# Graph attention, linear attention and mixture-of-experts layer over 3750 nodes

A Trainium2 kernel in raw Bass, and a series of changes to it. Each change is traced through the code, then its result is given.

Each engine runs its own instruction stream, and counted semaphores order the streams; `hold` waits for a count that may depend on the loop index, and `Link` counts an engine's own instructions. One loop over 30 tiles of 125 nodes computes the per-relation features in `bank[0]` to `bank[3]` and accumulates the linear-attention sums in `bank[6 + c]`, with two slots in the `mk`, `ek`, `kt` and `vt` buffers. After an edge softmax by segmented scans, a loop of 147 steps gathers edge rows into a ring of three slots, sums them by one-hot matmuls into three PSUM banks, and has `add_step` add each bank to a row of `edge_sum` chosen at run time. A last loop over 10 groups of 375 nodes runs the router and eight experts. Semaphores such as `kvm`, `slot` and `agg_ev` are raised in advance by `sem_inc`, so that the first trips find their slots free.

## The inputs

The reference program's inputs, by name, type and shape:

~~~text
x: float32 [3750, 256]
src: int32 [60000]
dst: int32 [60000]
edge_type_8: int32 [60000]
L0_gnn_conv_weights: float32 [8, 4, 256, 64]
L0_gnn_attn_l: float32 [8, 4, 64]
L0_gnn_attn_r: float32 [8, 4, 64]
L0_gnn_h_bias: float32 [256]
L0_mix_Wq: float32 [256, 256]
L0_mix_Wk: float32 [256, 256]
L0_mix_Wv: float32 [256, 256]
L0_mix_Wm: float32 [256, 256]
L0_mix_W1: float32 [512, 512]
L0_mix_W2: float32 [512, 256]
L0_mix_g1: float32 [256]
L0_mix_b1: float32 [256]
L0_mix_g2: float32 [256]
L0_mix_b2: float32 [256]
L0_ffn_router_w: float32 [8, 256]
L0_ffn_w1: float32 [8, 256, 256]
L0_ffn_b1: float32 [8, 256]
L0_ffn_w2: float32 [8, 256, 256]
L0_ffn_b2: float32 [8, 256]
~~~

## The kernel

This version passes the check below. Parts that the changes do not touch are left out, as marked.

~~~python
from contextlib import ExitStack
import concourse.bass as bass
from concourse import mybir
ALU = mybir.AluOpType
ACT = mybir.ActivationFunctionType
AX = mybir.AxisListType.X
F32 = mybir.dt.float32
I32 = mybir.dt.int32
ds = bass.ds
N, D, R, H, E = 3750, 256, 8, 4, 60000
HD = D // H
RF = R * D
TN = 125
NT = N // TN
SJ = 3
SN = SJ * TN
NS = N // SN
GE, GJ = 512, 4
NG = -(-E // GE)
EP = NG * GE
EC = EP // 128
NSTEP = NG + NT - 1
NX = 8
KC = D // 128
AH = 32
LN_EPS, ATT_EPS = 1e-5, 1e-6
BIG = 1e38
W = D + H
U = 3
GC = 4
assert N % SN == 0 and EC % (2 * GC) == 0 and NSTEP % U == 0
class Link:
    def __init__(self, eng, sem):
        self.eng, self.sem, self.base, self.count = eng, sem, 0, 0
    def __call__(self, ins):
        ins.then_inc(self.sem, 1)
        self.count += 1
        return ins
    def wait(self):
        hold(self.eng, self.sem, self.base + self.count)
    def loop(self, trip, per):
        self.per, self.outer = per, self.count
        self.base, self.count = trip * per + self.count, 0
    def close(self, trips):
        assert self.count == self.per, (self.count, self.per)
        self.base, self.count = 0, self.outer + trips * self.per
def hold(eng, sem, value):
    eng.wait_ge(sem, value)
    if not isinstance(value, int):
        eng.nop(nofuse=True)
def build(nc, x, dst_ext, src_pad, type_pad, conv, attn_l, attn_r, h_bias, Wq, Wk, Wv, Wm, W1, W2,
          g1, b1, g2, b2, router, mw1, mb1, mw2, mb2, out, feat_t, l_t, r_t, rec_t):
    with ExitStack() as ctx:
        def sb(name, shape, dt=F32):
            return ctx.enter_context(nc.sbuf_tensor(name, shape, dt))
        def sem(name):
            return ctx.enter_context(nc.semaphore(name))
        psum = ctx.enter_context(nc.psum_tensor("psum", [128, 8, 512], F32))
# ... lines 59 to 108 left out
        arena_q = qt[:, :, :, :].rearrange("p a c n -> p (a c n)")
        mk, ek, kt = (arena_q[0:TN, n * 2 * D:(n + 1) * 2 * D].rearrange("p (u d) -> p u d", u=2) for n in range(3))
        vt = arena_q[0:TN, 6 * D:6 * D + 4 * 129].rearrange("p (u c n) -> p u c n", u=2, c=KC)
        onehot = arena_q[:, 0:U * GJ * TN].rearrange("p (u j n) -> p u j n", u=U, j=GJ)
# ... lines 113 to 125 left out
        thr = sb("thr", [NG, NT - 1])
        path_cmp = sb("path_cmp", [NG, 2, NSTEP])
        ones = sb("ones", [128, 128])
        path_f = sb("path_f", [128, 3, NSTEP])
        path_i = sb("path_i", [1, 2, NSTEP + 1], I32)
        rec_b = sb("rec_b", [128, U, GJ, 2 + H])
        dst_rel = sb("dst_rel", [128, U, GJ])
# ... lines 133 to 141 left out
        s = {k: sem("s_" + k) for k in (
            "x wts conv attn edges last moe1 consts dve act pool stats std xs tp lr_x xt lr lr_ev lr_out "
            "wlr f_xt f_kv f_pe01 f_pe f_act f_dve f_out stored kvm mk ek kt vt kv_ready q q_mn q_ex q_t nd msg m ms_var "
            "ms_sd ms tpm msT h1 h_act h2 h2_var h2_sd h2_done idx gath0 gath1 gath_use a_tail a_tp a_row a_tpb "
            "a_sub a_ex rec_out path_c path_p path_r rec_in0 rec_in1 rec_in2 row_in0 row_in1 row_in2 slot oh "
            "agg_ev rw_tp rw_ev x2_var x2_sd x2n x2tp x2T lg lg_x lg_ex cmb cmb_tp cmT bias bias_ev up hid down acc outd").split()}
        rec_in = [s["rec_in0"], s["rec_in1"], s["rec_in2"]]
        row_in = [s["row_in0"], s["row_in1"], s["row_in2"]]
# ... lines 150 to 161 left out
        WTS = 16 * 15
        def bcast(v, parts):
            return v.rearrange("(a n) -> a n", a=1).broadcast_to([parts, v.shape[0]])
        block = ctx.enter_context(nc.Block())
        @block.sync
        def _(sp):
# ... lines 168 to 214 left out
            sp.wait_ge(s["path_r"], 1)
            with sp.Fori(0, NSTEP // U) as i:
                for u in range(U):
                    hold(sp, s["oh"], U * i + u + 1)
# ... lines 219 to 225 left out
        def _(pool):
# ... lines 227 to 246 left out
            def ask(u, col):
                link(pool.tensor_copy(idx_st[:, u, 0, :], rec_idx[:, ds(col, GC)]))
                link(pool.tensor_copy(idx_st[:, u, 1, :], idx_r[:, ds(col, GC)]))
                link.wait()
                for n, rows in ((0, l_rows), (1, r_rows)):
                    for c in range(GC):
                        pool.indirect_dma_start(out=lr_ring[:, u, n, c, :], out_offset=None, in_=rows,
                                                in_offset=bass.IndirectOffsetOnAxis(ap=idx_st[:, u, n, c:c + 1], axis=0),
                                                ).then_inc(gath[u], 16)
            def take(u, col, times):
                hold(pool, gath[u], times * (2 * GC * 16))
                link(pool.tensor_tensor(logits[:, ds(col, GC), :], lr_ring[:, u, 0], lr_ring[:, u, 1], ALU.add))
                link.wait()
            turns = EC // (2 * GC)
            ask(0, 0)
            with pool.Fori(0, turns - 1) as i:
                link.loop(i, 6)
                ask(1, 2 * GC * i + GC)
                take(0, 2 * GC * i, i + 1)
                ask(0, 2 * GC * i + 2 * GC)
                take(1, 2 * GC * i + GC, i + 1)
            link.close(turns - 1)
            ask(1, (2 * turns - 1) * GC)
            take(0, (2 * turns - 2) * GC, turns)
            take(1, (2 * turns - 1) * GC, turns)
            pool.drain().then_inc(s["gath_use"], 1)
            pool.wait_ge(s["f_out"], 16 * NT)
            with pool.Fori(0, NSTEP // U) as i:
                for u in range(U):
                    hold(pool, rec_in[u], 16 * i + 16)
                    hold(pool, s["slot"], U * i + u + 1)
                    for j in range(GJ):
                        pool.indirect_dma_start(out=ring[:, u, j, 0:D], out_offset=None, in_=feat_rows,
                                                in_offset=bass.IndirectOffsetOnAxis(ap=rec_b[:, u, j, 0:1].bitcast(I32), axis=0),
                                                ).then_inc(row_in[u], 16)
        @block.scalar
        def _(act):
            act.wait_ge(s["stats"], 1)
            act.wait_ge(s["consts"], 1)
            act.activation(rstd[:, :, 0], mv[:, :, 1], ACT.Sqrt, bias=eps_t[0:TN, :]).then_inc(s["std"], 1)
            act.sem_inc(s["lr_x"], 2)
            with act.Fori(0, NT // 2) as i:
                for u in range(2):
                    t = 2 * i + u
                    hold(act, s["tp"], t + 3)
                    hold(act, s["lr"], t + 1)
                    v = bank[u][:, 0:256].rearrange("p (c n) -> p c n", c=KC)[:, :, 0:TN]
                    act.activation(xt[:, u], v, ACT.Copy).then_inc(s["xt"], 1)
                    act.activation(xnT[:, :, ds(t * TN, TN)], v, ACT.Copy).then_inc(s["lr_x"], 1)
            act.wait_ge(s["lr_x"], NT + 2)
            act.wait_ge(s["lr"], NT + 2)
            act.sem_inc(s["vt"], 2)
            act.sem_inc(s["f_act"], 1)
            with act.Fori(0, NT // 2) as i:
                for u in range(2):
                    t = 2 * i + u
                    hold(act, s["f_pe"], t + 1)
                    act.activation(xt[:, u], xnT[:, :, ds(t * TN, TN)], ACT.Copy).then_inc(s["f_xt"], 1)
                    hold(act, s["mk"], t + 1)
                    act.activation(ek[:, u, :], mk[:, u, :], ACT.Exp).then_inc(s["ek"], 1)
                    hold(act, s["kt"], t + 3)
                    hold(act, s["kvm"], t + 1)
                    act.activation(vt[:, u, :, 0:128], bank[4 + u][0:TN, D:2 * D].rearrange("p (c n) -> p c n", c=KC),
                                   ACT.Copy).then_inc(s["vt"], 1)
                    hold(act, s["f_pe01"], t + 1)
                    hold(act, s["stored"], t + 1)
                    act.activation(feat_s[:, u, 0:1024].rearrange("p (n w) -> p n w", n=2), psum[0:TN, 0:2, :],
                                   ACT.Copy).then_inc(s["f_act"], 1)
            act.wait_ge(s["lr_out"], 32)
            act.sem_inc(s["h_act"], 1)
            with act.Fori(0, NS) as k:
                hold(act, s["q_mn"], k + 1)
                act.activation(qt[:, 1], qt[:, 0], ACT.Exp).then_inc(s["q_ex"], 1)
                hold(act, s["ms_var"], k + 1)
                act.activation(sd2[:, :, 0], mv2[:, :, 1], ACT.Sqrt, bias=eps_t[0:TN, :]).then_inc(s["ms_sd"], 1)
                hold(act, s["tpm"], k + 1)
                for c in range(KC):
                    act.activation(msT[:, c, :], bank[6 + c][:, 0:SN], ACT.Identity, scale=colv[:, c:c + 1],
                                   bias=colv[:, KC + c:KC + c + 1]).then_inc(s["msT"], 1)
                hold(act, s["h1"], k + 1)
                act.activation(hT[:, :, :], psum[:, 0:4, 0:SN], ACT.Relu).then_inc(s["h_act"], 1)
                hold(act, s["h2_var"], k + 1)
                act.activation(sd2[:, :, 0], mv2[:, :, 1], ACT.Sqrt, bias=eps_t[0:TN, :]).then_inc(s["h2_sd"], 1)
            act.wait_ge(s["a_sub"], 1)
            act.activation(logits, run_max[:, :, :], ACT.Exp).then_inc(s["a_ex"], 1)
            act.sem_inc(s["hid"], 2)
            with act.Fori(0, NS) as k:
                hold(act, s["x2_var"], k + 1)
                act.activation(sd2[:, :, 0], mv2[:, :, 1], ACT.Sqrt, bias=eps_t[0:TN, :]).then_inc(s["x2_sd"], 1)
                hold(act, s["x2tp"], k + 1)
                act.activation(msT[:, :, :], psum[:, 0:2, 0:SN], ACT.Copy).then_inc(s["x2T"], 1)
                hold(act, s["lg_x"], k + 1)
                act.activation(lg_s[:, 1], lg_s[:, 0], ACT.Exp).then_inc(s["lg_ex"], 1)
                for e in range(NX):
                    hold(act, s["up"], NX * k + e + 1)
                    hold(act, s["down"], NX * k + e + 1)
                    h0 = (e % 2) * KC
                    for c in range(KC):
                        ins = act.activation(hT[:, h0 + c, :], bank[h0 + c][:, 0:SN], ACT.Gelu, bias=mb1_s[:, e, c:c + 1])
                    ins.then_inc(s["hid"], 1)
        @block.vector
        def _(dve):
            link = Link(dve, s["dve"])
            def layer_stats():
                link.wait()
                for j in range(SJ):
                    ins = dve.bn_aggr(mv2[:, j, :], st2[:, j, :])
                return ins
            dve.wait_ge(s["edges"], 16 * 5)
            link(dve.scalar_tensor_tensor(out=rec_idx, in0=src_a[:, :], scalar=float(R), in1=typ_a[:, :], op0=ALU.mult, op1=ALU.add))
            link(dve.tensor_copy(rec[:, :, 1], dst3[:, 1, :]))
            link(dve.tensor_scalar(idx_r[:, :], dst3[:, 1, :], float(N - 1), float(R), ALU.min, ALU.mult))
            link(dve.tensor_tensor(new_run[:, :], dst3[:, 0, :], dst3[:, 1, :], ALU.not_equal))
            link(dve.tensor_tensor(end_run[:, :], dst3[:, 1, :], dst3[:, 2, :], ALU.not_equal))
            link.wait()
            link(dve.tensor_scalar(new_run[:, :], new_run[:, :], -BIG, None, ALU.mult))
            link(dve.tensor_scalar(end_run[:, :], end_run[:, :], -BIG, None, ALU.mult))
# ... lines 364 to 377 left out
            dve.wait_ge(s["path_p"], 1)
            link(dve.tensor_copy(path_f[:, 1, :], bank[6][:, 0:NSTEP]))
            link.wait()
            link(dve.tensor_tensor(path_f[:, 2, :], path_f[:, 0, :], path_f[:, 1, :], ALU.subtract))
            link(dve.tensor_copy(path_i[0:1, 0, 0:NSTEP], path_f[0:1, 1, :]))
            link(dve.memset(path_i[0:1, 1, :], 0))
            link.wait()
            link(dve.tensor_copy(path_i[0:1, 1, 1:NSTEP + 1], path_f[0:1, 2, :]))
            link.wait()
            dve.tensor_scalar(path_f[:, 2, :], path_f[:, 2, :], float(TN), None, ALU.mult).then_inc(s["path_r"], 1)
# ... lines 388 to 436 left out
            dve.tensor_copy(lr_s[:, :, :].rearrange("p t w -> p (t w)"),
                            psum[0:TN, 4:8, :].rearrange("p b w -> p (b w)")[:, 0:NT * 2 * R * H]).then_inc(s["lr_ev"], 1)
            dve.sem_inc(s["kt"], 2)
            dve.sem_inc(s["f_dve"], 1)
            with dve.Fori(0, NT // 2) as i:
                for u in range(2):
                    t = 2 * i + u
                    k_ps = bank[4 + u][0:TN, 0:D]
                    hold(dve, s["f_kv"], t + 1)
                    dve.tensor_scalar(mk[:, u, :], k_ps, 0.0, None, ALU.min).then_inc(s["mk"], 1)
                    hold(dve, s["ek"], t + 1)
                    hold(dve, s["kvm"], t + 1)
                    dve.scalar_tensor_tensor(out=kt[:, u, :], in0=k_ps, scalar=0.0, in1=ek[:, u, :],
                                             op0=ALU.max, op1=ALU.add).then_inc(s["kt"], 1)
                    hold(dve, s["f_pe"], t + 3)
                    hold(dve, s["stored"], t + 1)
                    dve.tensor_copy(feat_s[:, u, 1024:2048].rearrange("p (n w) -> p n w", n=2),
                                    psum[0:TN, 2:4, :]).then_inc(s["f_dve"], 1)
            dve.wait_ge(s["kvm"], NT + 3)
            for c in range(KC):
                link(dve.scalar_tensor_tensor(out=kv_m[:, c, :], in0=bank[6 + c][:, 0:128], scalar=1.0 / N,
# ... lines 458 to 506 left out
            def flip(ap, back):
                return ap[:, ::-1] if back else ap
            for back in range(2):
                marks = end_run if back else new_run
                for again in range(2):
                    for h in range(H):
                        src = run_max[:, :, h] if back or again else logits[:, :, h]
                        link(dve.tensor_tensor_scan(flip(run_max[:, :, h], back), flip(marks[:, :], back), flip(src, back),
                                                    cin[:, h:h + 1] if again else -BIG, ALU.add, ALU.max))
                    link.wait()
                    if again:
                        continue
                    edge = 0 if back else EC - 1
                    link(dve.tensor_copy(tailf[:, 0, :], run_max[:, edge, :]))
                    link(dve.tensor_reduce(tailf[:, 1, 0:1], marks[:, :], AX, ALU.min))
                    link.wait()
                    link(dve.tensor_copy(tailf[:, 1, 1:H], tailf[:, 1, 0:1].broadcast_to([128, H - 1])))
                    link(dve.memset(carry[:, :], -BIG))
                    link.wait()
                    dve.sem_inc(s["a_tail"], 1)
                    dve.wait_ge(s["a_tp"], back + 1)
                    link(dve.tensor_copy(rowf[:, :, :], bank[0][0:H, 0:256].rearrange("p (a n) -> p a n", a=2)))
                    link.wait()
                    link(dve.tensor_tensor_scan(flip(carry[:, 1:129], back), flip(rowf[:, 1, :], back), flip(rowf[:, 0, :], back),
                                                -BIG, ALU.add, ALU.max))
                    link.wait()
                    dve.sem_inc(s["a_row"], 1)
                    dve.wait_ge(s["a_tpb"], back + 1)
                    link(dve.tensor_copy(cin[:, :], bank[1][:, 0:H]))
                    link.wait()
            dve.tensor_tensor(run_max[:, :, :], logits, run_max[:, :, :], ALU.subtract).then_inc(s["a_sub"], 1)
            dve.wait_ge(s["h1"], NS)
            dve.memset(arena_n[:, :], 0.0).then_inc(s["dve"], 1)
            link.count += 1
            link.wait()
            dve.sem_inc(s["oh"], U)
            dve.sem_inc(s["agg_ev"], 2)
            def add_step(at, psum_row):
                b = dve.value_load(path_i[0:1, 1, at], min_val=0, max_val=NT - 1)
                row = edge_sum[:, ds(b, 1), :].rearrange("p t w -> p (t w)")
                dve.tensor_tensor(row, row, psum_row[0:TN, 0:W], ALU.add).then_inc(s["agg_ev"], 1)
            with dve.Fori(0, NSTEP // U) as i:
                link.loop(i, 3 * U)
                for u in range(U):
                    st = U * i + u
                    hold(dve, row_in[u], 16 * GJ * i + 16 * GJ)
                    rows = ring[:, u, :, 0:D].rearrange("p j (h d) -> p j h d", h=H)
                    ex = rec_b[:, u, :, 2:2 + H]
                    link(dve.tensor_scalar(dst_rel[:, u, :], rec_b[:, u, :, 1], path_f[:, 2, ds(st, 1)], None, ALU.subtract))
                    link(dve.tensor_copy(ring[:, u, :, D:W], ex))
                    link(dve.tensor_tensor(rows, rows, ex.unsqueeze(3).broadcast_to([128, GJ, H, HD]), ALU.mult))
                    link.wait()
                    dve.tensor_tensor(onehot[:, u], iota_n[:, 0:TN].unsqueeze(1).broadcast_to([128, GJ, TN]),
                                      dst_rel[:, u, :].unsqueeze(2).broadcast_to([128, GJ, TN]), ALU.is_equal).then_inc(s["oh"], 1)
                    hold(dve, s["slot"], st + U)
                    hold(dve, s["agg_ev"], st + 2)
                    add_step(ds(st, 1), bank[(u - 1) % U])
            link.close(NSTEP // U)
            dve.wait_ge(s["slot"], NSTEP + U)
            dve.wait_ge(s["agg_ev"], NSTEP + 2)
            add_step(slice(NSTEP, NSTEP + 1), bank[U - 1])
            dve.wait_ge(s["agg_ev"], NSTEP + 3)
            den = edge_sum[:, :, D:W]
            link(dve.tensor_scalar(den, den, 1e-30, None, ALU.max))
            link.wait()
            link(dve.reciprocal(den, den))
            link.wait()
            dve.sem_inc(s["acc"], 2)
            with dve.Fori(0, NS) as k:
                link.loop(k, 35)
                rows = node_sum[:, ds(k * SJ, SJ), :]
                for j in range(SJ):
                    t = k * SJ + j
                    v = edge_sum[:, ds(t, 1), 0:D].rearrange("p t (h d) -> p (t h) d", h=H)
                    link(dve.tensor_tensor(v, v, edge_sum[:, ds(t, 1), D:W].rearrange("p t h -> p (t h)").unsqueeze(2)
                                           .broadcast_to([TN, H, HD]), ALU.mult))
                link.wait()
                link(dve.tensor_tensor(rows, rows, edge_sum[:, ds(k * SJ, SJ), 0:D], ALU.add))
                link.wait()
                for j in range(SJ):
                    link(dve.bn_stats(st2[:, j, :], node_sum[:, ds(k * SJ + j, 1), :].rearrange("p t w -> p (t w)")))
                layer_stats().then_inc(s["x2_var"], 1)
                hold(dve, s["x2_sd"], k + 1)
                link(dve.reciprocal(sd2[:, :, 0], sd2[:, :, 0]))
                link.wait()
                for j in range(SJ):
                    link(dve.tensor_scalar(ms[:, j, :], node_sum[:, ds(k * SJ + j, 1), :].rearrange("p t w -> p (t w)"),
                                           mv2[:, j, 0:1], sd2[:, j, :], ALU.subtract, ALU.mult))
                link.wait()
                dve.sem_inc(s["x2n"], 1)
                link(dve.tensor_tensor(rows, rows, ms[:, :, :], ALU.add))
                hold(dve, s["lg"], k + 1)
                lg, pr = bank[2][0:TN, 0:SJ * NX].rearrange("p (j n) -> p j n", j=SJ), lg_s[:, 2]
                def wide(ap):
                    return ap.unsqueeze(2).broadcast_to([TN, SJ, NX])
                link(dve.tensor_reduce(rt[:, 0, :], lg, AX, ALU.max))
                link.wait()
                dve.tensor_tensor(lg_s[:, 0], lg, wide(rt[:, 0, :]), ALU.subtract).then_inc(s["lg_x"], 1)
                hold(dve, s["lg_ex"], k + 1)
                link(dve.tensor_reduce(rt[:, 1, :], lg_s[:, 1], AX, ALU.add))
                link.wait()
                link(dve.reciprocal(rt[:, 1, :], rt[:, 1, :]))
                link.wait()
                link(dve.tensor_tensor(pr, lg_s[:, 1], wide(rt[:, 1, :]), ALU.mult))
                link.wait()
                for j in range(SJ):
                    link(dve.max(top[:, j, :], lg_s[:, 2, j, :]))
                link.wait()
                for j in range(SJ):
                    link(dve.max_index(top_i[:, j, :], top[:, j, :], lg_s[:, 2, j, :]))
                link(dve.tensor_tensor(rt[:, 2, :], top[:, :, 0], top[:, :, 1], ALU.add))
                link.wait()
# ... lines 619 to 632 left out
                dve.tensor_tensor(lg_s[:, 3], lg_s[:, 0], lg_s[:, 1], ALU.add).then_inc(s["cmb"], 1)
                hold(dve, s["cmb_tp"], k + 1)
                dve.tensor_copy(combT[:, :], bank[7][0:NX, 0:SN]).then_inc(s["cmT"], 1)
                def add_rows(j, y, scale):
                    row = node_sum[:, ds(k * SJ + j, 1), :].rearrange("p t w -> p (t w)")
                    return dve.scalar_tensor_tensor(out=row, in0=y, scalar=scale, in1=row, op0=ALU.mult, op1=ALU.add)
                hold(dve, s["bias"], k + 1)
                for j in range(SJ):
                    link(add_rows(j, bias_at[j], 1.0))
                link.wait()
                dve.sem_inc(s["bias_ev"], 1)
                for e in range(NX):
                    hold(dve, s["down"], NX * k + e + 3)
                    for j in range(SJ):
                        ins = add_rows(j, y_at[e % 2][j], lg_s[:, 3, j, e:e + 1])
                    ins.then_inc(s["acc"], 1)
                    hold(dve, s["acc"], NX * k + e + 3)
            link.close(NS)
        @block.tensor
        def _(pe):
            def product(out_ap, pairs, sem_=None, **kw):
                for n, (w, m) in enumerate(pairs):
                    ins = pe.matmul(out_ap, w, m, start=n == 0, stop=n == len(pairs) - 1, skip_group_check=True)
                return ins
            pe.wait_ge(s["wts"], WTS)
            pe.wait_ge(s["consts"], 1)
            for c in range(KC):
                ins = pe.transpose(bank[7][:, c * NX:(c + 1) * NX], rw_s[:, c * 128:(c + 1) * 128], ident[0:NX, 0:NX])
            ins.then_inc(s["rw_tp"], 1)
            pe.wait_ge(s["path_c"], 1)
            product(bank[6][:, 0:NSTEP], [(ones[0:NG, :], path_cmp[:, 1, :])]).then_inc(s["path_p"], 1)
            pe.wait_ge(s["wlr"], 2)
            pe.wait_ge(s["rw_ev"], 1)
            pe.wait_ge(s["path_r"], 1)
            pe.sem_inc(s["tp"], 2)
            pe.sem_inc(s["lr"], 2)
            lr_ps = psum[0:TN, 4:8, :].rearrange("p b w -> p (b w)")
            with pe.Fori(0, NT // 2) as i:
                for u in range(2):
                    t = 2 * i + u
                    hold(pe, s["xs"], t + 1)
                    hold(pe, s["lr_x"], t + 1)
                    for c in range(KC):
                        ins = pe.transpose(bank[u][:, c * 128:c * 128 + TN], xs[:, u, c * 128:(c + 1) * 128], ident[0:TN, 0:TN])
                    ins.then_inc(s["tp"], 1)
                    hold(pe, s["xt"], t + 1)
                    product(lr_ps[:, ds(t * 2 * R * H, 2 * R * H)], [(xt[:, u, c, :], w_lr[:, c, :]) for c in range(KC)]).then_inc(s["lr"], 1)
            pe.wait_ge(s["lr_ev"], 1)
            pe.wait_ge(s["lr_x"], NT + 2)
            for c in range(KC):
                ins = pe.matmul(bank[6 + c][:, 0:129], zeros[0:TN, 0:128], zeros[0:TN, 0:129], start=True, stop=False, skip_group_check=True)
            ins.then_inc(s["kvm"], 1)
            pe.wait_ge(s["kvm"], 1)
            pe.sem_inc(s["kvm"], 1)
            pe.sem_inc(s["f_pe"], 2)
            with pe.Fori(0, NT // 2) as i:
                for u in range(2):
                    t = 2 * i + u
                    hold(pe, s["f_xt"], t + 1)
                    hold(pe, s["vt"], t + 1)
                    hold(pe, s["kt"], t + 1)
                    product(bank[4 + u][0:TN, :], [(xt[:, u, c, :], wkv[:, c, :]) for c in range(KC)]).then_inc(s["f_kv"], 1)
                    hold(pe, s["f_act"], t + 1)
                    for n in range(2):
                        ins = product(bank[n][0:TN, :], [(xt[:, u, c, :], conv_w[:, c, n * 512:(n + 1) * 512]) for c in range(KC)])
                    ins.then_inc(s["f_pe01"], 1)
                    hold(pe, s["f_dve"], t + 1)
                    for n in range(2, 4):
                        ins = product(bank[n][0:TN, :], [(xt[:, u, c, :], conv_w[:, c, n * 512:(n + 1) * 512]) for c in range(KC)])
                    ins.then_inc(s["f_pe"], 1)
                    hold(pe, s["kt"], t + 3)
                    hold(pe, s["vt"], t + 3)
                    for c in range(KC):
                        ins = pe.matmul(bank[6 + c][:, 0:129], kt[:, u, c * 128:(c + 1) * 128], vt[:, u, c, :],
                                        start=False, stop=False, skip_group_check=True)
                    ins.then_inc(s["kvm"], 1)
            for c in range(KC):
                ins = pe.matmul(bank[6 + c][:, 0:129], zeros[0:TN, 0:128], zeros[0:TN, 0:129], start=False, stop=True, skip_group_check=True)
            ins.then_inc(s["kvm"], 1)
            pe.wait_ge(s["f_act"], NT + 1)
            pe.wait_ge(s["f_dve"], NT + 1)
            pe.wait_ge(s["kv_ready"], 1)
            with pe.Fori(0, NS) as k:
                hold(pe, s["h_act"], k + 1)
                for o in range(KC):
                    ins = product(bank[o][:, 0:SN], [(wqm[:, 0, c, o * 128:(o + 1) * 128], xnT[:, c, ds(k * SN, SN)]) for c in range(KC)])
                ins.then_inc(s["q"], 1)
                hold(pe, s["q_t"], k + 1)
                hold(pe, s["h2_done"], k + 1)
                for c in range(KC):
                    product(bank[2 + c][:, 0:SN], [(kv_m[:, c, :], qt[:, 2, c, :])])
                    ins = product(bank[4 + c][:, 0:SN], [(ks_m[:, c, :], qt[:, 2, c, :])])
                ins.then_inc(s["nd"], 1)
                hold(pe, s["msg"], k + 1)
                for j in range(SJ):
                    ins = product(bank[j][0:TN, 0:D], [(msgT[:, c, j * TN:(j + 1) * TN], wqm[:, 1, c, :]) for c in range(KC)])
                ins.then_inc(s["m"], 1)
                hold(pe, s["ms"], k + 1)
                for j in range(SJ):
                    for c in range(KC):
                        ins = pe.transpose(bank[6 + c][:, j * TN:(j + 1) * TN], ms[:, j, c * 128:(c + 1) * 128], ident[0:TN, 0:TN])
                ins.then_inc(s["tpm"], 1)
                hold(pe, s["msT"], KC * k + KC)
                for o in range(2 * KC):
                    cols = slice(o * 128, (o + 1) * 128)
                    ins = product(bank[o][:, 0:SN], [(w1_s[:, c, cols], xnT[:, c, ds(k * SN, SN)]) for c in range(KC)]
                                  + [(w1_s[:, KC + c, cols], msT[:, c, :]) for c in range(KC)])
                ins.then_inc(s["h1"], 1)
                hold(pe, s["h_act"], k + 2)
                for j in range(SJ):
                    ins = product(bank[4 + j][0:TN, 0:D], [(hT[:, c, j * TN:(j + 1) * TN], w2_s[:, c, :]) for c in range(2 * KC)])
                ins.then_inc(s["h2"], 1)
            for back in range(2):
                pe.wait_ge(s["a_tail"], back + 1)
                for n in range(2):
                    ins = pe.transpose(bank[0][0:H, n * 128:(n + 1) * 128], tailf[:, n, :], ident[:, :])
                ins.then_inc(s["a_tp"], 1)
                pe.wait_ge(s["a_row"], back + 1)
                row = carry[:, 2:130] if back else carry[:, 0:128]
                pe.transpose(bank[1][:, 0:H], row, ident[0:H, 0:H]).then_inc(s["a_tpb"], 1)
            pe.wait_ge(s["a_sub"], 1)
            pe.wait_ge(s["h2_done"], NS + 1)
            product(bank[U - 1][0:TN, 0:132], [(zeros[:, 0:TN], zeros[:, 0:132])])
            product(bank[U - 1][0:TN, 132:W], [(zeros[:, 0:TN], zeros[:, 0:W - 132])]).then_inc(s["slot"], 1)
            pe.wait_ge(s["slot"], 1)
            pe.sem_inc(s["slot"], U - 1)
            with pe.Fori(0, NSTEP // U) as i:
                for u in range(U):
                    st = U * i + u
                    hold(pe, s["oh"], st + U + 1)
                    hold(pe, s["agg_ev"], st + 1)
                    product(bank[u][0:TN, 0:W], [(onehot[:, u, j, :], ring[:, u, j, :]) for j in range(GJ)]).then_inc(s["slot"], 1)
            pe.wait_ge(s["agg_ev"], NSTEP + 3)
            pe.wait_ge(s["moe1"], 16)
            pe.sem_inc(s["down"], 2)
            with pe.Fori(0, NS) as k:
                hold(pe, s["x2n"], k + 1)
                hold(pe, s["hid"], NX * k + 1)
                for j in range(SJ):
                    for c in range(KC):
                        ins = pe.transpose(bank[c][:, j * TN:(j + 1) * TN], ms[:, j, c * 128:(c + 1) * 128], ident[0:TN, 0:TN])
                ins.then_inc(s["x2tp"], 1)
                hold(pe, s["x2T"], k + 1)
                hold(pe, s["hid"], NX * k + 2)
                for j in range(SJ):
                    ins = product(bank[2][0:TN, j * NX:(j + 1) * NX], [(msT[:, c, j * TN:(j + 1) * TN], rwT[:, c, :]) for c in range(KC)])
                ins.then_inc(s["lg"], 1)
                def up(e):
                    hold(pe, s["hid"], NX * k + e + 1)
                    for o in range(KC):
                        ins = product(bank[(e % 2) * KC + o][:, 0:SN],
                                      [(mw1_s[:, e, c, o * 128:(o + 1) * 128], msT[:, c, :]) for c in range(KC)])
                    ins.then_inc(s["up"], 1)
                def down(e):
                    hold(pe, s["hid"], NX * k + e + 3)
                    hold(pe, s["acc"], NX * k + e + 1)
                    for j in range(SJ):
                        ins = product(y_at[e % 2][j], [(hT[:, (e % 2) * KC + c, j * TN:(j + 1) * TN], mw2_s[:, e, c, :]) for c in range(KC)])
                    ins.then_inc(s["down"], 1)
                up(0)
                hold(pe, s["cmb"], k + 1)
                up(1)
                hold(pe, s["acc"], NX * k + 2)
                for j in range(SJ):
                    ins = pe.transpose(bank[7][0:NX, j * TN:(j + 1) * TN], lg_s[:, 3, j, :], ident[0:TN, 0:TN])
                ins.then_inc(s["cmb_tp"], 1)
                hold(pe, s["cmT"], k + 1)
                for j in range(SJ):
                    ins = product(bias_at[j], [(combT[:, j * TN:(j + 1) * TN], mb2_s[:, :])])
                ins.then_inc(s["bias"], 1)
                hold(pe, s["bias_ev"], k + 1)
                down(0)
                for e in range(1, NX):
                    if e + 1 < NX:
                        up(e + 1)
                    down(e)
_INS = {"x": "x", "conv": "L0_gnn_conv_weights", "attn_l": "L0_gnn_attn_l", "attn_r": "L0_gnn_attn_r",
# ... lines 810 to 813 left out
def kernel(**inputs):
# ... lines 815 to 825 left out
    args = {k: nc.dram_tensor(f"in_{k}", a.shape, _mybir.dt.from_np(a.dtype), kind="ExternalInput").ap() for k, a in arrays.items()}
    args["out"] = nc.dram_tensor("out_0", (N, D), F32, kind="ExternalOutput").ap()
    for name, shape in (("feat_t", (N, RF)), ("l_t", (N, R * H)), ("r_t", (N, R * H)), ("rec_t", (EP, 2 + H))):
        args[name] = nc.dram_tensor(name, shape, F32).ap()
# ... lines 830 to 833 left out
~~~

## The check

Each version is built for the chip and then run in the instruction-level simulator with its race detector on. The run must end, and the outputs must be finite and agree with the reference within bounds. A version can fail by a data race (a PSUM bank conflict among them), a semaphore race, a deadlock, NaN or inf, wrong values, a read of memory that it has not written, or a refusal by the build. The simulator fills memory that was never written with NaN and refuses most reads of bytes that still belong to an earlier tile.

## Change 1, to the kernel above

~~~diff
--- before.py
+++ after.py
@@ -559,7 +559,6 @@
                     dve.tensor_tensor(onehot[:, u], iota_n[:, 0:TN].unsqueeze(1).broadcast_to([128, GJ, TN]),
                                       dst_rel[:, u, :].unsqueeze(2).broadcast_to([128, GJ, TN]), ALU.is_equal).then_inc(s["oh"], 1)
                     hold(dve, s["slot"], st + U)
-                    hold(dve, s["agg_ev"], st + 2)
                     add_step(ds(st, 1), bank[(u - 1) % U])
             link.close(NSTEP // U)
             dve.wait_ge(s["slot"], NSTEP + U)
@@ -682,7 +681,6 @@
             for c in range(KC):
                 ins = pe.matmul(bank[6 + c][:, 0:129], zeros[0:TN, 0:128], zeros[0:TN, 0:129], start=True, stop=False, skip_group_check=True)
             ins.then_inc(s["kvm"], 1)
-            pe.wait_ge(s["kvm"], 1)
             pe.sem_inc(s["kvm"], 1)
             pe.sem_inc(s["f_pe"], 2)
             with pe.Fori(0, NT // 2) as i:
~~~

The change drops the vector engine's in-loop `agg_ev` hold before `add_step`, and the tensor engine's wait on `kvm` between the zeroing matmuls and `sem_inc`. Two things are to be checked: whether each `add_step` reads its `edge_sum` row only after the previous one has written it, and whether every `kvm` threshold still implies the events it stands for when the first two increments are unordered.

After `add_step` of iteration `st - 1`, the vector engine issues three linked instructions of iteration `st`: the `dst_rel` subtract, the copy of `ex` and the multiply of `rows`. `link.wait()` blocks until `dve` has counted them, then come `onehot` and the next `add_step`. The Trainium skill, page "VectorE: DVE Perf Modes", says that a semaphore or one intervening DVE op removes a same-engine stale read; here a wait and four ops stand between. Each row is written before the next call reads it. The final call keeps its wait for `NSTEP + 2`.

`kvm` gets 1 from the zeroing matmul and 1 from `sem_inc`, in either order. The holds at `t + 1` ask 1 and 2 on the first two tiles. Ahead of them stand `hold(dve, s["f_kv"], t + 1)` and, on the scalar engine, `hold(act, s["kt"], t + 3)`, which follows the same `f_kv`. The product behind `f_kv` is issued after the zeroing matmul and after `sem_inc`, and matmuls complete in program order, so `kvm` is already 2. From `t = 2` on, 3 needs tile 0's accumulating matmul.

Verdict: it passes the check.

Result: the version passed the check.

## Change 2, on top of change 1

~~~diff
--- before.py
+++ after.py
@@ -559,10 +559,10 @@
                     dve.tensor_tensor(onehot[:, u], iota_n[:, 0:TN].unsqueeze(1).broadcast_to([128, GJ, TN]),
                                       dst_rel[:, u, :].unsqueeze(2).broadcast_to([128, GJ, TN]), ALU.is_equal).then_inc(s["oh"], 1)
                     hold(dve, s["slot"], st + U)
+                    hold(dve, s["agg_ev"], st + 2)
                     add_step(ds(st, 1), bank[(u - 1) % U])
             link.close(NSTEP // U)
             dve.wait_ge(s["slot"], NSTEP + U)
-            dve.wait_ge(s["agg_ev"], NSTEP + 2)
             add_step(slice(NSTEP, NSTEP + 1), bank[U - 1])
             dve.wait_ge(s["agg_ev"], NSTEP + 3)
             den = edge_sum[:, :, D:W]
~~~

The change puts back the in-loop `agg_ev` hold before `add_step` and removes the `agg_ev` wait for `NSTEP + 2` before the final `add_step`. Two things are to be checked: whether the restored hold's `st + 2` is always reached by earlier `add_step` calls, and whether the final `add_step` reads its `edge_sum` row only after the loop's last `add_step` has written it.

`dve.sem_inc(s["agg_ev"], 2)` starts the count at 2 and each `add_step` adds 1. Before iteration `st`, `st` calls have been issued on the same engine, and they bring the count to `st + 2`. The restored hold asks exactly that, 2 at `st = 0` and 148 at `st = 146`, so it is always reached and each call in the loop follows the one before.

The call at `st = 146` reads and writes its row and raises `agg_ev` to 149. The line now ahead of the final `add_step` is `dve.wait_ge(s["slot"], NSTEP + U)`, which asks 150: the product of step 146. That product held `oh` at `st + U + 1`, 150, which is the last `onehot`, and `agg_ev` at 147, which is the call of iteration 144.

The last `onehot` was issued just before the last `add_step` of the loop, so it proves nothing about that call. Both calls read and write `edge_sum` rows chosen by `path_i` at run time. The final read is unordered with the preceding write: a data race.

Verdict: it fails with a data race.

Result: the version failed with a data race.

~~~text
RaceCondition: Single-core race (core 0)
READ(arena_n) without proper synchronization with prior op WRITE(arena_n) which is DVE instruction #1310, but this READ is only synchronized with DVE instructions through #1309.
Prior Instruction I-1263 : DVE TensorTensor out=[dt.float32@arena_n_set:R[DVE_tmp_1268][[7800, 125], [1, 260]]] in=[dt.float32@arena_n_set:R[DVE_tmp_1268][[7800, 125], [1, 260]], dt.float32@psum_set+512:[[4096, 125], [1, 260]]] op=AluOpType.add  update:S[s_agg_ev]++1
Current Instruction I-1282 : DVE TensorTensor out=[dt.float32@arena_n_set:R[DVE_tmp_1287][[7800, 125], [1, 260]]] in=[dt.float32@arena_n_set:R[DVE_tmp_1287][[7800, 125], [1, 260]], dt.float32@psum_set+1024:[[4096, 125], [1, 260]]] op=AluOpType.add  update:S[s_agg_ev]++1
~~~

## Change 3, on top of change 1

~~~diff
--- before.py
+++ after.py
@@ -562,7 +562,6 @@
                     add_step(ds(st, 1), bank[(u - 1) % U])
             link.close(NSTEP // U)
             dve.wait_ge(s["slot"], NSTEP + U)
-            dve.wait_ge(s["agg_ev"], NSTEP + 2)
             add_step(slice(NSTEP, NSTEP + 1), bank[U - 1])
             dve.wait_ge(s["agg_ev"], NSTEP + 3)
             den = edge_sum[:, :, D:W]
@@ -681,6 +680,7 @@
             for c in range(KC):
                 ins = pe.matmul(bank[6 + c][:, 0:129], zeros[0:TN, 0:128], zeros[0:TN, 0:129], start=True, stop=False, skip_group_check=True)
             ins.then_inc(s["kvm"], 1)
+            pe.wait_ge(s["kvm"], 1)
             pe.sem_inc(s["kvm"], 1)
             pe.sem_inc(s["f_pe"], 2)
             with pe.Fori(0, NT // 2) as i:
~~~

The change removes the `agg_ev` wait for `NSTEP + 2` after the aggregation loop and restores the tensor engine's `kvm` wait before `sem_inc`. Two things are to be checked: whether the final `add_step` is ordered after the loop's last `add_step` when both address one `edge_sum` row, and whether the restored `kvm` wait is satisfied by the zeroing matmul's own increment.

Inside the loop, the three linked instructions and `link.wait()` stand between one `add_step` and the next, so each call finds the previous one complete. After the loop `link.close(NSTEP // U)` only adjusts Python counts, and the next instruction is `dve.wait_ge(s["slot"], NSTEP + U)`, 150.

`slot` starts at 3, so 150 is the product of step 146. That product waited for `oh` at 150, the last `onehot`, and for `agg_ev` at 147, which is 2 from `sem_inc` plus 145 calls. The vector engine issues that `onehot` one place ahead of the loop's last `add_step`, the 147th call, which raises `agg_ev` to 149. Nothing on the path to the final `add_step` asks for 149. When both address one row of `edge_sum`, the final call reads it with no order behind the preceding write.

On the tensor engine, the zeroing matmul carrying `.then_inc(s["kvm"], 1)` is issued before `pe.wait_ge(s["kvm"], 1)`. Its own increment meets the wait, so this place holds. The race is on the `edge_sum` row.

Verdict: it fails with a data race.

Result: the version failed with a data race.

~~~text
RaceCondition: Single-core race (core 0)
READ(arena_n) without proper synchronization with prior op WRITE(arena_n) which is DVE instruction #1310, but this READ is only synchronized with DVE instructions through #1309.
Prior Instruction I-1255 : DVE TensorTensor out=[dt.float32@arena_n_set:R[DVE_tmp_1260][[7800, 125], [1, 260]]] in=[dt.float32@arena_n_set:R[DVE_tmp_1260][[7800, 125], [1, 260]], dt.float32@psum_set+512:[[4096, 125], [1, 260]]] op=AluOpType.add  update:S[s_agg_ev]++1
Current Instruction I-1274 : DVE TensorTensor out=[dt.float32@arena_n_set:R[DVE_tmp_1279][[7800, 125], [1, 260]]] in=[dt.float32@arena_n_set:R[DVE_tmp_1279][[7800, 125], [1, 260]], dt.float32@psum_set+1024:[[4096, 125], [1, 260]]] op=AluOpType.add  update:S[s_agg_ev]++1
~~~

## Change 4, to the kernel above

~~~diff
--- before.py
+++ after.py
@@ -682,7 +682,6 @@
             for c in range(KC):
                 ins = pe.matmul(bank[6 + c][:, 0:129], zeros[0:TN, 0:128], zeros[0:TN, 0:129], start=True, stop=False, skip_group_check=True)
             ins.then_inc(s["kvm"], 1)
-            pe.wait_ge(s["kvm"], 1)
             pe.sem_inc(s["kvm"], 1)
             pe.sem_inc(s["f_pe"], 2)
             with pe.Fori(0, NT // 2) as i:
~~~

The change removes the tensor engine's wait on `kvm` between the zeroing matmuls of `bank[6 + c]` and the `sem_inc` of `kvm`. Two things are to be checked: whether waiters on `kvm` remain correct whichever of the first two increments lands first, and whether the first accumulating matmul into `bank[6 + c]` follows the zeroing matmul that opens the group.

`kvm` receives 1 when the second zeroing matmul completes and 1 from `sem_inc`, which the sequencer may run sooner. The waiters in the tile loop ask `t + 1`: 1, then 2. The vector engine passes `hold(dve, s["f_kv"], t + 1)` first. The scalar engine passes `hold(act, s["kt"], t + 3)` first, and 3 is tile 0's `kt` write, itself behind `f_kv` at 1. The product that raises `f_kv` is issued after `sem_inc` and completes after the zeroing matmuls. Both increments have then landed, whichever was first, and `kvm` is at least 2 at either hold. From `t = 2`, the value 3 needs tile 0's accumulating matmul, and `NT + 3`, 33, needs the closing one.

The zeroing matmuls open `bank[6]` and `bank[7]` with `start=True` over 129 columns. The accumulating ones use `start=False` on the same columns, later in the same queue. The Trainium skill, page "PSUM — Partial Sum Buffer", says that matmuls start and complete in program order and their writes land in issue order. The sums begin from the written zeros.

Verdict: it passes the check.

Result: the version passed the check.

## Change 5, on top of change 1

~~~diff
--- before.py
+++ after.py
@@ -562,7 +562,6 @@
                     add_step(ds(st, 1), bank[(u - 1) % U])
             link.close(NSTEP // U)
             dve.wait_ge(s["slot"], NSTEP + U)
-            dve.wait_ge(s["agg_ev"], NSTEP + 2)
             add_step(slice(NSTEP, NSTEP + 1), bank[U - 1])
             dve.wait_ge(s["agg_ev"], NSTEP + 3)
             den = edge_sum[:, :, D:W]
@@ -752,7 +751,6 @@
             pe.wait_ge(s["h2_done"], NS + 1)
             product(bank[U - 1][0:TN, 0:132], [(zeros[:, 0:TN], zeros[:, 0:132])])
             product(bank[U - 1][0:TN, 132:W], [(zeros[:, 0:TN], zeros[:, 0:W - 132])]).then_inc(s["slot"], 1)
-            pe.wait_ge(s["slot"], 1)
             pe.sem_inc(s["slot"], U - 1)
             with pe.Fori(0, NSTEP // U) as i:
                 for u in range(U):
~~~

The change removes the vector engine's `agg_ev` wait before the final `add_step`, and the tensor engine's `slot` wait between the zeroing products and `sem_inc`. Two things are to be checked: whether every `slot` threshold stays valid when `sem_inc` may precede the product's increment, and whether the final `add_step` reads `edge_sum` only after the loop's last `add_step` has written it.

The second zeroing product adds 1 to `slot` on completion and `pe.sem_inc(s["slot"], U - 1)` adds 2. `sem_inc` is a sequencer instruction and no longer waits for the product, so the count goes 1, 3 or 2, 3. The vector engine's first hold is `st + U`, 3, which takes both. The pool engine's first hold is `U * i + u + 1`, 1, and either increment meets it. A threshold that either of two unordered increments can meet, for a waiter that nothing places behind either of them, is a semaphore race.

For the final `add_step`, `slot` at 150 proves the product of step 146, which held `oh` at 150: the last `onehot`, issued just before the loop's last `add_step`. That call raises `agg_ev` to 149, and nothing waits for it before the final read of `edge_sum`. This second fault lies after all 147 steps, while the pool engine meets its hold at step 0, so the `slot` race comes first.

As long as `ring` and `zeros` share no bytes, a chip would not be harmed at the `slot` hold: the products touch `zeros` and PSUM, the gather writes `ring`. There the check's rule alone is broken.

Verdict: it fails with a semaphore race.

Result: the version failed with a semaphore race.

~~~text
SemaphoreRace: Pool (I-460) waits for semaphore $173 s_slot >= 1, which can be met by PE (I-1801) (incremented it to 1) and also by PE (I-1802) (incremented it to 3): on hardware the wait may pass after either.
~~~

## Change 6, on top of change 1

~~~diff
--- before.py
+++ after.py
@@ -752,7 +752,6 @@
             pe.wait_ge(s["h2_done"], NS + 1)
             product(bank[U - 1][0:TN, 0:132], [(zeros[:, 0:TN], zeros[:, 0:132])])
             product(bank[U - 1][0:TN, 132:W], [(zeros[:, 0:TN], zeros[:, 0:W - 132])]).then_inc(s["slot"], 1)
-            pe.wait_ge(s["slot"], 1)
             pe.sem_inc(s["slot"], U - 1)
             with pe.Fori(0, NSTEP // U) as i:
                 for u in range(U):
~~~

The change removes the tensor engine's wait on `slot` between the products that zero `bank[U - 1]` and the `sem_inc` by `U - 1`. Two things are to be checked: whether the first `add_step` reads `bank[U - 1]` only after the zeroing products have finished, and whether the pool engine's early `slot` holds still imply that the `ring` slots it fills are free.

Two products clear `bank[U - 1]`; the second carries `.then_inc(s["slot"], 1)`, and `sem_inc` adds `U - 1`, 2. The first `add_step` reads that bank behind `hold(dve, s["slot"], st + U)`, 3 at `st = 0`. Only both increments together give 3, and the two products complete in program order, so the bank is cleared before it is read.

The pool engine holds `slot` at `U * i + u + 1`: 1, 2, 3 for the first three fills of `ring`. The product's increment fires on completion. `sem_inc` runs on the sequencer, which need only have dispatched the products by then. The count may go 1, 3 or 2, 3, so the hold for 1 can be met by either of two increments that nothing orders. The hold for 2 also passes on `sem_inc` alone.

The check calls that a semaphore race, at the pool engine's hold for step 0. As long as `ring` and `zeros` share no bytes, a chip would not be harmed here: the products read `zeros` and write PSUM, the gather writes `ring`, and the vector engine's 3 still needs both. The rule is broken all the same.

Verdict: it fails with a semaphore race.

Result: the version failed with a semaphore race.

~~~text
SemaphoreRace: Pool (I-460) waits for semaphore $173 s_slot >= 1, which can be met by PE (I-1802) (incremented it to 1) and also by PE (I-1803) (incremented it to 3): on hardware the wait may pass after either.
~~~

## Change 7, to the kernel above

~~~diff
--- before.py
+++ after.py
@@ -302,9 +302,7 @@
                     t = 2 * i + u
                     hold(act, s["f_pe"], t + 1)
                     act.activation(xt[:, u], xnT[:, :, ds(t * TN, TN)], ACT.Copy).then_inc(s["f_xt"], 1)
-                    hold(act, s["mk"], t + 1)
-                    act.activation(ek[:, u, :], mk[:, u, :], ACT.Exp).then_inc(s["ek"], 1)
-                    hold(act, s["kt"], t + 3)
+                    hold(act, s["f_kv"], t + 1)
                     hold(act, s["kvm"], t + 1)
                     act.activation(vt[:, u, :, 0:128], bank[4 + u][0:TN, D:2 * D].rearrange("p (c n) -> p c n", c=KC),
                                    ACT.Copy).then_inc(s["vt"], 1)
~~~

The change removes the scalar engine's `Exp` of `mk` into `ek` with its increment, and has the `vt` copy wait on `f_kv` instead of `kt`. Two things are to be checked: whether scalar and vector reads of `bank[4 + u]` never overlap, and whether some instruction still fills `ek` and raises its semaphore to the `t + 1` that the vector engine holds on.

On tile 0 the product fills the 512 columns of `bank[4 + u]` and raises `f_kv` to 1. `hold(dve, s["f_kv"], t + 1)` then releases the minimum into `mk`, which reads columns 0 to 255 on 125 partitions. The new `hold(act, s["f_kv"], t + 1)` releases the `vt` copy, which reads columns 256 to 511 on the same partitions. The `kvm` hold asks 1, which the tensor engine supplied before the product, so it orders nothing between them. The removed hold on `kt` had put the copy behind the vector engine's last read of the bank. The Trainium skill, page "PSUM — Partial Sum Buffer", says that two engines on one bank and quadrant collide, reads against reads and disjoint columns included. These reads are unordered, and the conflict is real on a chip.

The removed `Exp` line also carried `.then_inc(s["ek"], 1)` and filled `ek[:, u, :]`, while `hold(dve, s["ek"], t + 1)` still asks 1 on tile 0. That second fault stops the vector engine only after the minimum, so the bank conflict is met first.

Verdict: it fails with a data race.

Result: the version failed with a data race.

~~~text
PsumBankConflict: PSUM bank conflict (core 0): Activation READ(psum) and the earlier DVE READ(psum) both use PSUM bank 4, partitions 0-31, and nothing orders them: the earlier instruction is DVE instruction #159 and engine Activation is only synchronized with DVE instructions through #158. Two engines may not access one 2048-byte PSUM bank within the same 32-partition quadrant at the same time, reads included and whether or not their bytes overlap (here partitions 0-124 on DVE and 0-124 on Activation): the bank is one single-ported RAM per partition and the hardware does not arbitrate. On trn2 the NEFF runs to completion and NRT reports TRAINIUM_NC_ERROR_TYPE_PSUM_COLLISION (NRT_EXEC_COMPLETED_WITH_ERR, code 1004), a colliding read can return corrupted data and a colliding Activation or DVE write is mostly dropped; measured for every pairing of a PE write, an Activation read or write and a DVE read or write in one block, clean across quadrants and across banks. Order the two with a semaphore wait, or put them on different banks. (neuron-cc's scheduler fences such pairs, in a pass concourse does not run; Tile serializes the accesses to each PSUM bank.)
[cut]
~~~
